# A change to a kernel

A Trainium2 kernel in raw Bass. Each change is traced through the code before it is run; then its result is given, and at the end why.

## The inputs

From the reference program:

~~~python
kernel_name = 'mk_seq_preln_d1_jaxref_r8_f7b0b5'
_drawn_inputs = setup_inputs
def setup_inputs(seed: int=0):
    np.random.seed(seed)
    _w = jnp.asarray
    def _L0_attn_setup():
        import jax, jax.numpy as jnp
        import numpy as np
        import math
        DIM, NHEAD, WINDOW = (128, 16, 128)
        DK = DIM // NHEAD
        key = jax.random.key(seed)
        k1, k2, k3 = jax.random.split(key, 3)
        x = jax.random.normal(k1, (4, 256, DIM), dtype=jnp.float32)
        w_qkv = jax.random.normal(k2, (3 * DIM, DIM), dtype=jnp.float32) * (1.0 / math.sqrt(DIM))
        w_proj = jax.random.normal(k3, (DIM, DIM), dtype=jnp.float32) * (1.0 / math.sqrt(DIM))
        return {'x': x, 'w_qkv': w_qkv, 'w_proj': w_proj}
    _L0_attn_in = _L0_attn_setup()
    def _L0_ffn_setup():
        import jax, jax.numpy as jnp
        import numpy as np
        TOPK = 8
        BN_EPS = 1e-05
        key = jax.random.key(seed)
        ks = jax.random.split(key, 5)
        b, n, d = (2, 128, 128)
        h, nk, kd = (8, 32, 128)
        ne = nk * nk
        scale = 0.02
        return {'inputs': jax.random.normal(ks[0], (b, n, d), jnp.float32), 'gamma': jnp.ones((d,), jnp.float32), 'beta': jnp.zeros((d,), jnp.float32), 'w_q': jax.random.normal(ks[1], (2 * h * kd, d), jnp.float32) * scale, 'keys': jax.random.normal(ks[2], (h, nk, 2, kd), jnp.float32) * scale, 'key_in': jax.random.normal(ks[3], (ne, d), jnp.float32) * scale, 'key_out': jax.random.normal(ks[4], (ne, d), jnp.float32) * scale}
    _L0_ffn_in = _L0_ffn_setup()
    _d = {'L0_attn_x': _L0_attn_in['x'], 'L0_attn_w_qkv': _L0_attn_in['w_qkv'], 'L0_attn_w_proj': _L0_attn_in['w_proj'], 'L0_ffn_gamma': _L0_ffn_in['gamma'], 'L0_ffn_beta': _L0_ffn_in['beta'], 'L0_ffn_w_q': _L0_ffn_in['w_q'], 'L0_ffn_keys': _L0_ffn_in['keys'], 'L0_ffn_key_in': _L0_ffn_in['key_in'], 'L0_ffn_key_out': _L0_ffn_in['key_out']}
    _x0 = _d['L0_attn_x']
    _d['L0_attn_x'] = jax.random.normal(jax.random.fold_in(jax.random.key(seed), 1), (16, 512, 128), dtype=_x0.dtype)
    del _x0
    return _d
def setup_inputs(seed=0):
    import zlib
    import numpy as np
    out = dict(_drawn_inputs(seed))
    spreads = {'L0_ffn_gamma': (1.0, 0.6), 'L0_ffn_beta': (0.0, 0.8)}
    factors = {'L0_ffn_w_q': 8.0, 'L0_ffn_keys': 8.0, 'L0_ffn_key_in': 8.0, 'L0_ffn_key_out': 8.0}
    for name, (base, spread) in spreads.items():
        noise = np.random.default_rng([zlib.crc32(name.encode()), seed]).standard_normal(out[name].shape)
        drawn = base * np.exp(spread * noise) if base else spread * noise
        out[name] = jnp.asarray(drawn.astype(out[name].dtype))
    for name, factor in factors.items():
        out[name] = (out[name] * factor).astype(out[name].dtype)
    return out
~~~

## The kernel

This version passes the check below. Parts that the changes do not touch are left out, as marked.

~~~python
from contextlib import ExitStack
import numpy as np
import concourse.bass as bass
from concourse import mybir
F32 = mybir.dt.float32
BF16 = mybir.dt.bfloat16
ACT = mybir.ActivationFunctionType
ALU = mybir.AluOpType
AX = mybir.AxisListType
P = 128
SEQS = 16
T = 512
TILES = T // P
# ... lines 14 to 28 stand in the diff
        return ctx.enter_context(nc.sbuf_tensor(name, shape, dt))
    def ps(name, shape, dt=F32):
        return ctx.enter_context(nc.psum_tensor(name, shape, dt))
    def sem(name):
        return ctx.enter_context(nc.semaphore(name))
    xs = x.rearrange("(s i p) c -> s p i c", i=TILES, p=P)
    x1s = x1_out.rearrange("(s i p) c -> s p i c", i=TILES, p=P)
    x2Ts = x2T_out.rearrange("c (s n) -> s c n", n=T)
    q_parts = nc.dram_tensor("q_parts", (3, P, T), BF16, kind="Internal").ap()
    k_parts = nc.dram_tensor("k_parts", (3, P, T), BF16, kind="Internal").ap()
    m_parts = nc.dram_tensor("m_parts", (3, H, T), BF16, kind="Internal").ap()
    wq = sb("wq", [P, 3 * P])
# ... lines 41 to 48 stand in the diff
    mv = sb("mv", [P, TILES, 2])
    ve = sb("ve", [P, TILES])
    half = sb("half", [P, TILES])
    rs = sb("rs", [P, TILES])
    xn = sb("xn", [P, TILES, P])
    xnT = [sb(f"xnT{b}", [P, T]) for b in range(2)]
    qp = sb("qp", [P, 3, T], BF16)
    kp = sb("kp", [P, 3, T], BF16)
    rq = sb("rq", [P, T])
    rk = sb("rk", [P, T])
    Q = [sb(f"Q{b}", [P, H, T], BF16) for b in range(2)]
    K = [sb(f"K{b}", [P, H, T], BF16) for b in range(2)]
    V = [sb(f"V{b}", [P, 2 * VSUB + SLOT_V]) for b in range(2)]
    mx = sb("mx", [P, H, TILES])
    mp = sb("mp", [HT, 3, P], BF16)
    rm = sb("rm", [HT, P])
    PT = sb("PT", [P, 8, SLOT_PT])
    U = [sb(f"U{b}", [P, 2, T]) for b in range(2)]
    rec = sb("rec", [P, 2, 2 * H])
    A = sb("A", [P, TILES, P])
    AT = sb("AT", [P, T])
    X1 = sb("X1", [P, TILES, P])
    t6 = sb("t6", [P, TILES, 6])
    tv = sb("tv", [P, TILES, 2])
    te = sb("te", [P, TILES])
    trs = sb("trs", [P, TILES])
    X2 = sb("X2", [P, TILES, P])
    X2T = sb("X2T", [P, T])
    SX = ps("SX", [P, 2, 256])
    SY = ps("SY", [P, 2, 512])
    TX = ps("TX", [P, 2, 256])
    TY = ps("TY", [P, 2, 512])
    PV = ps("PV", [P, T])
    MB = ps("MB", [P, TILES, P])
    names = ("waits_passed max_parts_stored memory_loaded keys_merged keys_copied consts_loaded "
             "v_pads_set k_ones_set x_variance x_rstd x_loaded xn_ready xn_turned xnT_ready q_product "
             "q_part1 q_rest q_part2 q_part3 k_product k_part1 k_rest k_part2 k_part3 v_product "
             "v_ready q_stored k_stored heads_0_7_loaded heads_8_15_loaded outer_scores inner_scores "
             "outer_maxima inner_maxima outer_scoresT inner_scoresT outer_exp inner_exp exp_masked "
             "values_product values_copied maxima_turned max_part1 max_rest max_part2 max_part3 "
             "max_rows_loaded att_turned att_normed attT_product attT_copied projected x1_ready "
             "x1_variance x1_rstd x2_ready x2_turned x2T_ready bn_stats_ready residual_loaded "
             "x1_stored x2T_stored x_stats x_means sums_inverted x1_stats x1_means first_loaded").split()
    S = {n: sem("a_" + n) for n in names}
    def steps(eng, do):
        for t in (-1, 0, 1):
            do(t, t)
        with eng.Fori(0, 6) as i:
            do(i * 2 + 2, 2)
# ... lines 98 to 105 stand in the diff
    def bank_free(pe, name, t, c):
        at = ORDER.index(name)
        for back in range(1, len(SHARED) + 1):
            j, dt = (at - back) % len(SHARED), -1 if back > at else 0
            _, _, off, sname, per, nth = SHARED[j]
            if 0 <= c + dt + off < SEQS:
                pe.wait_ge(S[sname], (t + dt + off) * per + nth)
                return
    def await_(eng, semaphore, count):
        eng.wait_ge(semaphore, count)
        eng.sem_inc(S["waits_passed"], 1)
    def v_slots(b):
        x = VSUB + SLOT_V // 2
        return V[b][:, 0:2 * x].rearrange("p (s x) -> p s x", s=2)[:, :, 0:VSUB].rearrange("p s (m w) -> p s m w", w=SLOT_V)
    block = ctx.enter_context(nc.Block())
# ... lines 121 to 127 stand in the diff
        sp.wait_ge(S["x_loaded"], 16)
        sp.dma_start(xin[1][:, :, :], xs[1]).then_inc(S["x_loaded"], 16)
        sp.wait_ge(S["x_loaded"], 32)
        for dst, src in [(WQF[:, :, :], w_q.rearrange("(g k) d -> k g d", k=P)), (KT[:, :], keysT)] + extra[1:]:
            sp.dma_start(dst, src).then_inc(S["memory_loaded"], 16)
# ... lines 133 to 150 stand in the diff
                    await_(sp, S["x1_ready"], t - 2)
                sp.dma_start(xres[:, :, :], xs[t - 2]).then_inc(S["residual_loaded"], 16)
            if 0 <= c - 1 < SEQS:
                await_(sp, S["max_part3"], (t - 1) * 2 + 2)
                shift_rows(t - 1, 1, (c - 1) % 2)
# ... lines 156 to 163 stand in the diff
                await_(sp, S["q_stored"], 16 * (t + 2))
                await_(sp, S["k_stored"], 16 * (t + 2))
                if c - 1 >= 0:
                    await_(sp, S["inner_scoresT"], (t - 1) * H + 8)
                if c >= 0 and c + 2 < SEQS:
                    sp.dma_start(xin[c % 2][:, :, :], xs[t + 2]).then_inc(S["x_loaded"], 16)
                if c <= 0:
                    sp.wait_ge(S["k_ones_set"], c + 2)
                back(t + 1, 0, (c + 1) % 2)
            if 0 <= c < SEQS:
                await_(sp, S["max_part3"], t * 2 + 1)
                shift_rows(t, 0, c % 2)
            if 0 <= c - 2 < SEQS:
                if c == SEQS + 1:
                    x1_first, x2T_first = first
                    sp.wait_ge(S["x1_stored"], 16)
# ... lines 180 to 182 left out
                await_(sp, S["x1_ready"], t - 1)
                sp.dma_start(x1s[t - 2], X1[:, :, :]).then_inc(S["x1_stored"], 16)
                await_(sp, S["x2T_ready"], t - 1)
                sp.dma_start(x2Ts[t - 2], X2T[:, :]).then_inc(S["x2T_stored"], 16)
            if 0 <= c + 1 < SEQS:
                if c - 1 >= 0:
                    await_(sp, S["inner_scoresT"], (t - 1) * H + 16)
                back(t + 1, 1, (c + 1) % 2)
        steps(sp, step)
        await_(sp, S["first_loaded"], 32)
        await_(sp, S["x1_stored"], 16 * SEQS)
        await_(sp, S["x2T_stored"], 16 * SEQS)
    @block.gpsimd
    def _(pool):
        nc.gpsimd.memset(half[:, :], -0.5).then_inc(S["v_pads_set"], 1)
        for b in range(2):
            nc.gpsimd.memset(V[b][:, :], 0.0).then_inc(S["v_pads_set"], 1)
        pool.wait_ge(S["v_pads_set"], 3)
        for b in range(2):
            nc.gpsimd.memset(v_slots(b)[:, :, :, DK:DK + 1], 1.0).then_inc(S["v_pads_set"], 1)
# ... lines 203 to 206 left out
        def step(t, c):
            for h in range(H):
# ... lines 209 to 211 left out
                if 0 <= c - 1 < SEQS:
                    pt = PT[:, h % 8, :]
                    y = pt[:, 512:1280].rearrange("p (j n) -> p j n", j=2)
                    await_(pool, S["outer_exp"], (t - 1) * H + h + 1)
                    mask(pt[:, 128:256], False, False).then_inc(S["exp_masked"], 1)
                    mask(pt[:, 256:384], False, True).then_inc(S["exp_masked"], 1)
# ... lines 218 to 224 stand in the diff
    @block.scalar
    def _(act):
        act.wait_ge(S["v_pads_set"], 5)
# ... lines 228 to 237 stand in the diff
                        act.wait_ge(S["v_product"], t)
                    nc.scalar.copy(xnT[1 - b][:, :].rearrange("p (i n) -> p i n", n=P), MB[:, :, :]).then_inc(S["xnT_ready"], 1)
                for hh, nm, src, dst, r, sc in ((5, "q", MB, qp, rq, DK ** -0.5), (7, "k", MB, kp, rk, 1.0)):
                    if h == hh and 0 <= c + 1 < SEQS:
                        act.wait_ge(S[nm + "_product"], t + 2)
                        if c >= 0:
                            act.wait_ge(S[nm + "_stored"], 16 * (t + 1))
                        nc.scalar.mul(dst[:, 0, :].rearrange("p (i n) -> p i n", n=P), src[:, :, :], sc).then_inc(S[nm + "_part1"], 1)
                    if h == hh + 1 and 0 <= c + 1 < SEQS:
                        act.wait_ge(S[nm + "_rest"], t + 2)
                        nc.scalar.copy(dst[:, 1, :], r[:, :]).then_inc(S[nm + "_part2"], 1)
                if h == 8 and c == -1:
                    act.wait_ge(S["keys_merged"], 1)
                    nc.scalar.copy(KM[:, :], MB[:, :, :].rearrange("p i n -> p (i n)")).then_inc(S["keys_copied"], 1)
                if h == 13 and 0 <= c < SEQS:
                    act.wait_ge(S["v_product"], t + 1)
                    if c >= 2:
# ... lines 255 to 261 stand in the diff
                        nc.scalar.copy(U[(c - ds_) % 2][:, g // 2, :], PV[:, :]).then_inc(S["values_copied"], 1)
                if h == 11 and 0 <= c - 2 < SEQS:
                    act.wait_ge(S["attT_product"], t - 1)
                    nc.scalar.copy(AT[:, :].rearrange("p (i n) -> p i n", n=P), MB[:, :, :]).then_inc(S["attT_copied"], 1)
                if h == 15 and 0 <= c - 2 < SEQS:
                    act.wait_ge(S["x2_turned"], t - 1)
                    if c - 2 >= 1:
# ... lines 269 to 291 stand in the diff
    @block.vector
    def _(dve):
        def stats(part, s, src, a6, av, ae, s1, s2, to):
            if part == 0:
                for i in range(TILES):
                    nc.vector.bn_stats(a6[:, i, :], src[:, i, :]).then_inc(s1, 1)
                return
            await_(dve, s1, (s + 1) * TILES)
            for i in range(TILES):
                nc.vector.bn_aggr(av[:, i, :], a6[:, i, :]).then_inc(s2, 1)
            dve.wait_ge(s2, (s + 1) * TILES)
            nc.vector.tensor_scalar(ae[:, :], av[:, :, 1], EPS, None, ALU.add).then_inc(to, 1)
        def norm(src, av, r, dst, to):
# ... lines 305 to 316 stand in the diff
                if 0 <= c < SEQS:
                    n = t * H + h + 1
                    dve.wait_ge(S["outer_scores"], n)
                    if h == 0 and c >= 1:
                        dve.wait_ge(S["maxima_turned"], t * 2 - 1)
# ... lines 322 to 333 stand in the diff
                if h == 1 and 0 <= c + 1 < SEQS:
                    stats(1, t + 1, xin[1 - b], st6, mv, ve, S["x_stats"], S["x_means"], S["x_variance"])
                if h == 3 and 0 <= c + 1 < SEQS:
                    dve.wait_ge(S["x_rstd"], t + 2)
                    if c >= 0:
# ... lines 339 to 448 stand in the diff
                    pe.transpose(MB[0:HT, 0, :], mx[:, 8:16, :].rearrange("p h i -> p (h i)"), idf[:, :]).then_inc(S["maxima_turned"], 1)
                if h == 9 and 0 <= c < SEQS:
                    bank_free(pe, "mt0", t, c)
                    pe.wait_ge(S["inner_maxima"], t * H + 8)
                    pe.transpose(MB[0:HT, 0, :], mx[:, 0:8, :].rearrange("p h i -> p (h i)"), idf[:, :]).then_inc(S["maxima_turned"], 1)
                if h == 4 and 0 <= c + 1 < SEQS:
                    bank_free(pe, "xnT", t, c)
                    pe.wait_ge(S["xn_ready"], t + 2)
                    for i in range(TILES):
                        o = pe.transpose(MB[:, i, :], xn[:, i, :], idf[:, :])
                    o.then_inc(S["xn_turned"], 1)
                if h == 5 and 0 <= c + 1 < SEQS:
                    bank_free(pe, "q", t, c)
                    pe.wait_ge(S["xnT_ready"], t + 2)
                    pe.matmul(MB[:, :, :], wq[:, 0:P], xnT[1 - b][:, :], start=True, stop=True).then_inc(S["q_product"], 1)
                if h == 7 and 0 <= c + 1 < SEQS:
                    bank_free(pe, "k", t, c)
                    pe.matmul(MB[:, :, :], wq[:, P:2 * P], xnT[1 - b][:, :], start=True, stop=True).then_inc(S["k_product"], 1)
                if h == 8 and c == -1:
                    pe.wait_ge(S["memory_loaded"], 16 * (2 + len(extra) - 1))
                    pe.wait_ge(S["k_rest"], 1)
# ... lines 470 to 480 left out
                for i, sl in enumerate(ASLOT):
                    if h == sl and 0 <= c - 2 < SEQS:
# ... lines 483 to 487 left out
                        o.then_inc(S["att_turned"], 1)
                if h == 11 and 0 <= c - 2 < SEQS:
                    bank_free(pe, "at", t, c)
                    for i in range(TILES):
                        o = pe.transpose(MB[:, i, :], A[:, i, :], idf[:, :])
                    o.then_inc(S["attT_product"], 1)
                if h == 12 and 0 <= c - 2 < SEQS:
                    bank_free(pe, "pj", t, c)
                    for i in range(TILES):
                        o = pe.matmul(MB[:, i, :], AT[:, i * P:(i + 1) * P], wp[:, :], start=True, stop=True)
                    o.then_inc(S["projected"], 1)
                if h == 15 and 0 <= c - 2 < SEQS:
                    bank_free(pe, "x2T", t, c)
                    pe.wait_ge(S["x2_ready"], t - 1)
                    for i in range(TILES):
# ... lines 503 to 512 stand in the diff
GN = GT * P
FH = 8
NK = 32
NE = NK * NK
BLK = NE // P
TOPK = 8
# ... lines 519 to 526 left out
def ffn(nc, ctx, x1, x2T, KM, key_in, key_out, gb, ident, bnst, first, out):
    def sb(name, shape, dt=F32):
        return ctx.enter_context(nc.sbuf_tensor(name, shape, dt))
    def ps(name, shape, dt=F32):
        return ctx.enter_context(nc.psum_tensor(name, shape, dt))
    def sem(name):
        return ctx.enter_context(nc.semaphore(name))
# ... lines 534 to 541 left out
    X2T = [first[1], sb("X2T1", [P, GN])]
    X1 = [first[0], sb("X11", [P, GT, P])]
# ... lines 544 to 546 left out
    SIM = [sb(f"SIM{b}", [P, 2, FH, NK]) for b in range(4)]
# ... lines 548 to 559 left out
    MB = ps("MB2", [P, GN])
# ... lines 561 to 567 left out
    S = {n: sem("f_" + n) for n in names}
# ... lines 569 to 576 left out
    def wait_pos(eng, s, v):
        if not isinstance(v, int) or v > 0:
            eng.wait_ge(s, v)
    def await_(eng, semaphore, count):
        eng.wait_ge(semaphore, count)
        eng.sem_inc(S["waits_passed"], 1)
    block = ctx.enter_context(nc.Block())
    @block.sync
    def _(sp):
        sp.sem_inc(S["x2T_loaded"], 16)
        sp.sem_inc(S["x1_loaded"], 16)
        def group(g, b, more):
            real = not (isinstance(g, int) and g == 0)
            if more:
                await_(sp, S["x2T_loaded"], (g + 1) * 16)
                if real:
                    await_(sp, S["bn_rows"], g)
                    await_(sp, S["expert_copied"], g * BLK)
                sp.dma_start(X2T[1 - b][:, :], x2Tg[g + 1]).then_inc(S["x2T_loaded"], 16)
            if real:
                store(g - 1, 1 - b)
            if more:
                await_(sp, S["x1_loaded"], (g + 1) * 16)
                sp.dma_start(X1[1 - b][:, :, :], x1g[g + 1]).then_inc(S["x1_loaded"], 16)
        def store(g, b):
            await_(sp, S["out_copied"], (g + 1) * GT)
            sp.dma_start(outg[g], OUT[b][:, :, :]).then_inc(S["out_stored"], 16)
            await_(sp, S["out_stored"], (g + 1) * 16)
        steps(sp, group)
        store(GROUPS - 1, 1)
    def pair_sums(eng, j, h, q):
        sx = SIM[q][:, 0, h, :].unsqueeze(2).broadcast_to([P, NK, NK])
        sy = SIM[q][:, 1, h, :].unsqueeze(1).broadcast_to([P, NK, NK])
        return eng.tensor_tensor(SUM[(q * FH + h) % RING][:, :].rearrange("p (i j) -> p i j", i=NK), sx, sy, ALU.add)
    def sum_buffer_free(eng, j, h):
        wait_pos(eng, S["weights_masked"], j * FH + h - RING + 1)
    @block.gpsimd
    def _(pool):
# ... lines 615 to 627 left out
    def _(act):
        def sim_copy(j, q):
            act.wait_ge(S["sim_product"], j + 1)
            nc.scalar.copy(SIM[q][:, :, :, :].rearrange("p a h k -> p (a h k)"), MB[:, :]).then_inc(S["sim_copied"], 1)
# ... lines 632 to 636 left out
        def o_copy(g, b, e):
            act.wait_ge(S["expert_product"], g * BLK + e + 1)
            nc.scalar.copy(GE[b][:, e, :], MB[:, :]).then_inc(S["expert_copied"], 1)
        def bnt(g, b):
            act.wait_ge(S["x2T_loaded"], (g + 1) * 16)
            nc.scalar.activation(BNT[b][:, :], X2T[b][:, :], ACT.Identity, scale=ab[:, 0:1], bias=ab[:, 1:2]).then_inc(S["bn_rows"], 1)
# ... lines 643 to 702 left out
    def _(dve):
# ... lines 704 to 713 left out
        def choose(part, j, r, q):
            if part == 0:
                await_(dve, S["sim_copied"], j + 1)
            if part < 4:
                for e in range(4 * part, 4 * part + 4):
                    to = M8X[q] if e < FH else M8Y[q]
# ... lines 720 to 722 left out
            if part == 4:
# ... lines 724 to 730 left out
                nc.vector.tensor_tensor(CD[:, :, 16:20], x[:, :, 4:8], y[:, :, 0:1].broadcast_to([P, FH, 4]), ALU.add).then_inc(S["candidates"], 1)
            if part == 5:
                await_(dve, S["candidates"], j + 1)
# ... lines 734 to 737 left out
                nc.vector.tensor_tensor(D8[:, :, :], TOP[q][:, :, :], CD[:, :, 0:1].broadcast_to([P, FH, TOPK]), ALU.subtract).then_inc(S["top_less_max"], 1)
            if part == 6:
                dve.wait_ge(S["top_exp"], j + 1)
                nc.vector.tensor_reduce(Z[:, :], E8[:, :, :], AX.X, ALU.add).then_inc(S["exp_sum"], 1)
            if part == 7:
                dve.wait_ge(S["log_sum"], j + 1)
                nc.vector.scalar_tensor_tensor(out=NB[q][:, :], in0=LZ[:, :], scalar=-1.0, in1=TOP[q][:, :, 0], op0=ALU.mult, op1=ALU.subtract).then_inc(S["bias_ready"], 1)
        dve.wait_ge(S["x2T_loaded"], 16)
        nc.vector.tensor_scalar(BNT[0][:, :], X2T[0][:, :], ab[:, 0:1], ab[:, 1:2], ALU.mult, ALU.add).then_inc(S["bn_rows"], 1)
        for part in range(8):
            choose(part, 0, 0, 0)
        def experts(j, g, b, k):
# ... lines 750 to 752 left out
            nc.vector.tensor_tensor(CT[k % 2][:, :, :], WT[:, :, :], GE[b][:, :, k * P:(k + 1) * P], ALU.mult).then_inc(S["experts_weighted"], 1)
        def group(g, b, more):
            for k in range(GT):
# ... lines 756 to 759 left out
                for h in range(FH):
# ... lines 761 to 767 left out
                    nc.vector.scalar_tensor_tensor(out=W[h % WRING][:, :], in0=SUM[(k * FH + h) % RING][:, :], scalar=TOP[q][:, h, TOPK - 1:TOPK],
                                                   in1=E[h % 2][:, :], op0=ALU.is_ge, op1=ALU.mult).then_inc(S["weights_masked"], 1)
# ... lines 770 to 772 left out
    def _(pe):
        def similar(j, b, k):
            pe.matmul(MB[:, :], BNT[b][:, k * P:(k + 1) * P], KM[:, :], start=True, stop=True).then_inc(S["sim_product"], 1)
        def o_block(b, e):
            pe.matmul(MB[:, :], key_in[:, e * P:(e + 1) * P], X2T[b][:, :], start=True, stop=True).then_inc(S["expert_product"], 1)
# ... lines 778 to 830 left out
def program(nc, x, w_qkvT, w_projT, ident, identb, band, w_q, keysT, key_inT, key_out, gb, out):
    x1 = nc.dram_tensor("x1", (SEQS * T, P), F32, kind="Internal").ap()
    x2T = nc.dram_tensor("x2T", (P, SEQS * T), F32, kind="Internal").ap()
    with ExitStack() as both:
        def sb(name, shape):
            return both.enter_context(nc.sbuf_tensor(name, shape, F32))
# ... lines 837 to 841 left out
        bnst = sb("bnst", [P, SEQS, 6])
        first = [sb("X1_first", [P, TILES, P]), sb("X2T_first", [P, T])]
        extra = [(idf[:, :], ident), (KI[:, :], key_inT), (KO[:, :, :], key_out), (GB[:, :], gb)]
        with ExitStack() as ctx:
            attention(nc, ctx, x, w_qkvT, w_projT, identb, band, w_q, keysT, idf, bnst, KM, extra, x1, x2T, first)
        with ExitStack() as ctx:
            ffn(nc, ctx, x1, x2T, KM, KI, KO, GB, idf, bnst, first, out)
def kernel(L0_attn_x, L0_attn_w_qkv, L0_attn_w_proj, L0_ffn_gamma, L0_ffn_beta, L0_ffn_w_q, L0_ffn_keys,
           L0_ffn_key_in, L0_ffn_key_out):
    import ml_dtypes
    import numpy as np
    import concourse.bacc as bacc
    from concourse.bass_utils import run_bass_kernel_spmd
    w = np.asarray(L0_attn_w_qkv).reshape(3, P, P)
    dh = [w[n].reshape(H, DK, P).transpose(1, 0, 2).reshape(P, P) for n in range(2)]
# ... lines 857 to 869 stand in the diff
        "key_out": np.asarray(L0_ffn_key_out).reshape(BLK, P, P).transpose(1, 0, 2),
        "gb": np.stack([np.asarray(L0_ffn_gamma), np.asarray(L0_ffn_beta)], axis=1),
    }
    arrays = {name: np.ascontiguousarray(a) for name, a in arrays.items()}
    nc = bacc.Bacc("TRN2", target_bir_lowering=False, num_devices=1)
    args = {name: nc.dram_tensor("in_" + name, a.shape, mybir.dt.from_np(a.dtype), kind="ExternalInput").ap()
            for name, a in arrays.items()}
    out = nc.dram_tensor("out_0", (SEQS * T, P), F32, kind="ExternalOutput").ap()
    program(nc, out=out, **args)
    ran = run_bass_kernel_spmd(nc, [{"in_" + name: a for name, a in arrays.items()}], core_ids=[0])
    return ran.results[0]["out_0"].reshape(SEQS, T, P)
~~~

## The check

Each version is built for the chip and then run in the instruction-level simulator with its race detector on. The run must end, and the outputs must be finite and agree with the reference within bounds. A version can fail by a data race, a semaphore race, a deadlock, NaN or inf, wrong values, a read of memory that it has not written, or a refusal by the build. The simulator fills memory that was never written with NaN and refuses most reads of bytes that still belong to an earlier tile.

## Change 1, to the kernel above

~~~diff
--- before.py
+++ after.py
@@ -14,15 +14,17 @@
 H = 16
 DK = P // H
 EPS = 1e-5
-TERMS = 9
-KQ = TERMS * DK
+TERMS = ((0, 3), (1, 2), (2, 1))
+KQ = DK * sum(n for _, n in TERMS)
 SHIFT = 3
+HALF = P // 2
+LOADS = 16 * 2 * sum(1 + n for _, n in TERMS)
 HT = H // 2 * TILES
 TWO_ONES = float(np.array([0x3F803F80], np.uint32).view(np.float32)[0])
 SLOT_V = 32
 SLOT_PT = 1280
-VSLOT = ((6, 1), (10, 1), (14, 1), (2, 2))
-ASLOT = (3, 8)
+VSLOT = ((4, 1), (8, 1), (12, 1), (0, 2))
+ASLOT = (6, 8)
 VSUB = TILES * H // 2 * SLOT_V
 def attention(nc, ctx, x, w_qkvT, w_projT, identb, band, w_q, keysT, idf, bnst, KM, extra, x1_out, x2T_out, first):
     def sb(name, shape, dt=F32):
@@ -41,8 +43,8 @@
     wp = sb("wp", [P, P])
     WQF = sb("WQF", [P, 2 * FH, P])
     KT = sb("KT", [P, 2 * FH * NK])
-    idb = sb("idb", [P, P], BF16)
-    bandb = sb("bandb", [P, 2 * P], BF16)
+    idb = sb("idb", [P, 2, P], BF16)
+    bandb = sb("bandb", [P, 2, 3 * P], BF16)
     xin = [sb(f"xin{b}", [P, TILES, P]) for b in range(2)]
     xres = sb("xres", [P, TILES, P])
     st6 = sb("st6", [P, TILES, 6])
@@ -98,8 +100,8 @@
             do(i * 2 + 3, 3)
         for t in (14, 15, 16, 17):
             do(t, t)
-    SHARED = [(1, "mt1", -1, "max_rest", 2, 2), (3, "att0", -2, "att_normed", 2, 1), (4, "xnT", 1, "xnT_ready", 1, 1),
-              (5, "q", 1, "q_rest", 1, 1), (7, "k", 1, "k_rest", 1, 1), (8, "att1", -2, "att_normed", 2, 2),
+    SHARED = [(1, "mt1", -1, "max_rest", 2, 2), (4, "xnT", 1, "xnT_ready", 1, 1), (5, "q", 1, "q_rest", 1, 1),
+              (6, "att0", -2, "att_normed", 2, 1), (7, "k", 1, "k_rest", 1, 1), (8, "att1", -2, "att_normed", 2, 2),
               (9, "mt0", 0, "max_rest", 2, 1), (11, "at", -2, "attT_copied", 1, 1),
               (12, "pj", -2, "x1_ready", 1, 1), (13, "v", 0, "v_ready", 1, 1), (15, "x2T", -2, "x2T_ready", 1, 1)]
     ORDER = [n for _, n, *_ in SHARED]
@@ -121,7 +123,7 @@
     @block.sync
     def _(sp):
         sp.dma_start(xin[0][:, :, :], xs[0]).then_inc(S["x_loaded"], 16)
-        for dst, src in ((wq[:, :], w_qkvT), (wp[:, :], w_projT), (idb[:, :], identb), (bandb[:, :], band)):
+        for dst, src in ((wq[:, :], w_qkvT), (wp[:, :], w_projT), (idb[:, :, :], identb), (bandb[:, :, :], band)):
             sp.dma_start(dst, src).then_inc(S["consts_loaded"], 16)
         for dst, src in extra[:1]:
             sp.dma_start(dst, src).then_inc(S["consts_loaded"], 16)
@@ -133,18 +135,19 @@
         def back(t, half_, b):
             hs = slice(8 * half_, 8 * half_ + 8)
             to = S["heads_0_7_loaded"] if half_ == 0 else S["heads_8_15_loaded"]
-            for a in range(3):
-                sp.dma_start(K[b][24 * a:24 * a + 24, hs, :],
-                             k_parts.rearrange("a (d h) n -> (a d) h n", h=H)[:, hs, :]).then_inc(to, 16)
-                for e in range(3):
-                    r = 24 * a + 8 * e
-                    sp.dma_start(Q[b][r:r + 8, hs, :],
-                                 q_parts[a].rearrange("(d h) n -> d h n", h=H)[:, hs, :]).then_inc(to, 16)
+            for r in (0, HALF):
+                for e, n in TERMS:
+                    sp.dma_start(K[b][r:r + DK * n, hs, :],
+                                 k_parts[0:n].rearrange("a (d h) n -> (a d) h n", h=H)[:, hs, :]).then_inc(to, 16)
+                    for a in range(n):
+                        sp.dma_start(Q[b][r + DK * a:r + DK * a + DK, hs, :],
+                                     q_parts[e].rearrange("(d h) n -> d h n", h=H)[:, hs, :]).then_inc(to, 16)
+                    r += DK * n
         def shift_rows(t, half_, b):
             hs = slice(8 * half_, 8 * half_ + 8)
             sp.dma_start(m_parts[:, hs, :].rearrange("r h (i n) -> (h i) r n", n=P), mp[:, :, :]).then_inc(S["max_parts_stored"], 16)
             await_(sp, S["max_parts_stored"], 16 * (2 * t + half_ + 1))
-            sp.dma_start(Q[b][KQ:KQ + 3, hs, :], m_parts[:, hs, :]).then_inc(S["max_rows_loaded"], 16)
+            sp.dma_start(Q[b][HALF + KQ:HALF + KQ + SHIFT, hs, :], m_parts[:, hs, :]).then_inc(S["max_rows_loaded"], 16)
         def step(t, c):
             if 0 <= c - 2 < SEQS:
                 if c - 3 >= 0:
@@ -156,8 +159,8 @@
             if 0 <= c + 1 < SEQS:
                 await_(sp, S["q_part3"], t + 2)
                 if c >= 0:
-                    await_(sp, S["heads_0_7_loaded"], 16 * 12 * (t + 1))
-                    await_(sp, S["heads_8_15_loaded"], 16 * 12 * (t + 1))
+                    await_(sp, S["heads_0_7_loaded"], LOADS * (t + 1))
+                    await_(sp, S["heads_8_15_loaded"], LOADS * (t + 1))
                 sp.dma_start(q_parts.rearrange("a p n -> p a n"), qp[:, :, :]).then_inc(S["q_stored"], 16)
                 await_(sp, S["k_part3"], t + 2)
                 sp.dma_start(k_parts.rearrange("a p n -> p a n"), kp[:, :, :]).then_inc(S["k_stored"], 16)
@@ -218,7 +221,7 @@
                     await_(pool, S["inner_exp"], (t - 1) * H + h + 1)
                     mask(y[:, :, 0:128], True, True).then_inc(S["exp_masked"], 1)
                     mask(y[:, :, 256:384], True, False).then_inc(S["exp_masked"], 1)
-                if h == 13 and 0 <= c - 2 < SEQS:
+                if h == 14 and 0 <= c - 2 < SEQS:
                     pool.wait_ge(S["x1_variance"], t - 1)
                     nc.gpsimd.tensor_tensor(trs[:, :], te[:, :], half[:, :], ALU.pow).then_inc(S["x1_rstd"], 1)
         steps(pool, step)
@@ -228,10 +231,25 @@
         def step(t, c):
             b = c % 2
             for h in range(H):
+                if 0 <= c - 1 < SEQS:
+                    pt = PT[:, h % 8, :]
+                    n = (t - 1) * H + h + 1
+                    act.wait_ge(S["outer_scoresT"], n)
+                    if h >= 8:
+                        act.wait_ge(S["values_product"], (t - 1) * 4 + (h - 8) // 4 + 1)
+                    elif c - 1 >= 1:
+                        act.wait_ge(S["values_product"], (t - 2) * 4 + 2 + h // 4 + 1)
+                    nc.scalar.activation(pt[:, 0:512], TX[:, :, :].rearrange("p j n -> p (j n)"), ACT.Exp).then_inc(S["outer_exp"], 1)
+                    act.wait_ge(S["inner_scoresT"], n)
+                    nc.scalar.activation(pt[:, 512:1280].rearrange("p (j n) -> p j n", j=2), TY[:, :, 0:384], ACT.Exp).then_inc(S["inner_exp"], 1)
                 if h == 1 and 0 <= c - 1 < SEQS:
-                    shift(t - 1, 2)
+                    shift_part1(t - 1, 2)
+                if h == 2 and 0 <= c - 1 < SEQS:
+                    shift_part2(t - 1, 2)
                 if h == 9 and 0 <= c < SEQS:
-                    shift(t, 1)
+                    shift_part1(t, 1)
+                if h == 10 and 0 <= c < SEQS:
+                    shift_part2(t, 1)
                 if h == 4 and 0 <= c + 1 < SEQS:
                     act.wait_ge(S["xn_turned"], t + 2)
                     if c - 1 >= 0:
@@ -255,7 +273,7 @@
                         act.wait_ge(S["values_product"], (t - 1) * 4)
                     nc.scalar.copy(v_slots(b)[:, :, :, 0:DK], MB[:, :, :].rearrange("p (s i) (m d) -> p s (i m) d", s=2, d=DK)).then_inc(S["v_ready"], 1)
                 for g, (sl, ds_) in enumerate(VSLOT):
-                    if g % 2 and h == sl and 0 <= c - ds_ < SEQS:
+                    if g % 2 and h == sl + 3 and 0 <= c - ds_ < SEQS:
                         act.wait_ge(S["values_product"], (t - ds_) * 4 + g + 1)
                         if c - ds_ >= 2:
                             act.wait_ge(S["att_turned"], (t - ds_ - 1) * 2)
@@ -269,23 +287,13 @@
                         act.wait_ge(S["x2T_stored"], 16 * (t - 2))
                         act.wait_ge(S["bn_stats_ready"], t - 2)
                     nc.scalar.copy(X2T[:, :].rearrange("p (i n) -> p i n", n=P), MB[:, :, :]).then_inc(S["x2T_ready"], 1)
-                if 0 <= c - 1 < SEQS:
-                    pt = PT[:, h % 8, :]
-                    n = (t - 1) * H + h + 1
-                    act.wait_ge(S["outer_scoresT"], n)
-                    if h >= 8:
-                        act.wait_ge(S["values_product"], (t - 1) * 4 + (h - 8) // 4 + 1)
-                    elif c - 1 >= 1:
-                        act.wait_ge(S["values_product"], (t - 2) * 4 + 2 + h // 4 + 1)
-                    nc.scalar.activation(pt[:, 0:512], TX[:, :, :].rearrange("p j n -> p (j n)"), ACT.Exp).then_inc(S["outer_exp"], 1)
-                    act.wait_ge(S["inner_scoresT"], n)
-                    nc.scalar.activation(pt[:, 512:1280].rearrange("p (j n) -> p j n", j=2), TY[:, :, 0:384], ACT.Exp).then_inc(S["inner_exp"], 1)
-        def shift(s, nth):
+        def shift_part1(s, nth):
             act.wait_ge(S["maxima_turned"], s * 2 + nth)
             prev = (s * 2 + nth - 1)
             if not isinstance(prev, int) or prev >= 1:
                 act.wait_ge(S["max_rows_loaded"], prev * 16)
             nc.scalar.mul(mp[:, 0, :], MB[0:HT, 0, :], -1.0).then_inc(S["max_part1"], 1)
+        def shift_part2(s, nth):
             act.wait_ge(S["max_rest"], s * 2 + nth)
             nc.scalar.copy(mp[:, 1, :], rm[:, :]).then_inc(S["max_part2"], 1)
         steps(act, step)
@@ -305,12 +313,54 @@
             for i in range(TILES):
                 o = nc.vector.tensor_scalar(dst[:, i, :], src[:, i, :], av[:, i, 0:1], r[:, i:i + 1], ALU.subtract, ALU.mult)
             o.then_inc(to, 1)
-        def shift(s, nth):
+        def shift_rest(s, nth):
             dve.wait_ge(S["max_part1"], s * 2 + nth)
             nc.vector.scalar_tensor_tensor(out=rm[:, :], in0=MB[0:HT, 0, :], scalar=-1.0, in1=mp[:, 0, :],
                                            op0=ALU.mult, op1=ALU.subtract).then_inc(S["max_rest"], 1)
+        def shift_part3(s, nth):
             dve.wait_ge(S["max_part2"], s * 2 + nth)
             nc.vector.tensor_tensor(mp[:, 2, :], rm[:, :], mp[:, 1, :], ALU.subtract).then_inc(S["max_part3"], 1)
+        def x2_stats(t):
+            dve.wait_ge(S["x2T_ready"], t + 1)
+            nc.vector.bn_stats(bnst[:, t, :] if isinstance(t, int) else bnst[:, bass.ds(t, 1), :].rearrange("p o n -> p (o n)"), X2T[:, :]).then_inc(S["bn_stats_ready"], 1)
+        def between(t, c, h):
+            if h == 2 and 0 <= c - 1 < SEQS:
+                shift_rest(t - 1, 2)
+            if h == 3 and 0 <= c - 1 < SEQS:
+                shift_part3(t - 1, 2)
+            if h == 10 and 0 <= c < SEQS:
+                shift_rest(t, 1)
+            if h == 11 and 0 <= c < SEQS:
+                shift_part3(t, 1)
+            for hh, nm, dst, r, sc in ((5, "q", qp, rq, DK ** -0.5), (7, "k", kp, rk, 1.0)):
+                if h == hh + 1 and 0 <= c + 1 < SEQS:
+                    dve.wait_ge(S[nm + "_part1"], t + 2)
+                    nc.vector.scalar_tensor_tensor(out=r[:, :].rearrange("p (i n) -> p i n", n=P), in0=MB[:, :, :], scalar=sc,
+                                                   in1=dst[:, 0, :].rearrange("p (i n) -> p i n", n=P),
+                                                   op0=ALU.mult, op1=ALU.subtract).then_inc(S[nm + "_rest"], 1)
+                if h == hh + 2 and 0 <= c + 1 < SEQS:
+                    dve.wait_ge(S[nm + "_part2"], t + 2)
+                    nc.vector.tensor_tensor(dst[:, 2, :], r[:, :], dst[:, 1, :], ALU.subtract).then_inc(S[nm + "_part3"], 1)
+            for i, sl in enumerate(ASLOT):
+                if h == sl + 1 and 0 <= c - 2 < SEQS:
+                    n = (t - 2) * 2 + i + 1
+                    dve.wait_ge(S["att_turned"], n)
+                    hv = MB[:, :, :].rearrange("p g (h e) -> p (g h) e", e=SLOT_V // 2)
+                    nc.vector.reciprocal(rec[:, i, :], hv[:, :, DK]).then_inc(S["sums_inverted"], 1)
+                    dve.wait_ge(S["sums_inverted"], n)
+                    nc.vector.tensor_tensor(A[:, 2 * i:2 * i + 2, :].rearrange("p i (h d) -> p (i h) d", d=DK), hv[:, :, 0:DK],
+                                            rec[:, i, :].unsqueeze(2).broadcast_to([P, 2 * H, DK]), ALU.mult).then_inc(S["att_normed"], 1)
+            if h == 13 and 0 <= c - 2 < SEQS:
+                dve.wait_ge(S["projected"], t - 1)
+                dve.wait_ge(S["residual_loaded"], 16 * (t - 1))
+                if c - 2 >= 1:
+                    dve.wait_ge(S["x1_stored"], 16 * (t - 2))
+                nc.vector.tensor_tensor(X1[:, :, :], MB[:, :, :], xres[:, :, :], ALU.add).then_inc(S["x1_ready"], 1)
+            if h == 15 and 0 <= c - 2 < SEQS:
+                dve.wait_ge(S["x1_rstd"], t - 1)
+                norm(X1, tv, trs, X2, S["x2_ready"])
+            if h == 1 and 0 <= c - 3 < SEQS:
+                x2_stats(t - 3)
         def step(t, c):
             b = c % 2
             for h in range(H):
@@ -322,12 +372,10 @@
                     if h == 8 and c >= 1:
                         dve.wait_ge(S["maxima_turned"], t * 2)
                     nc.vector.tensor_reduce(mx[:, h, 0:4:3], SX[:, :, :], AX.X, ALU.max).then_inc(S["outer_maxima"], 1)
-                    dve.wait_ge(S["inner_scores"], n)
+                between(t, c, h)
+                if 0 <= c < SEQS:
+                    dve.wait_ge(S["inner_scores"], 2 * n)
                     nc.vector.tensor_reduce(mx[:, h, 1:3], SY[:, :, 0:384], AX.X, ALU.max).then_inc(S["inner_maxima"], 1)
-                if h == 1 and 0 <= c - 1 < SEQS:
-                    shift(t - 1, 2)
-                if h == 9 and 0 <= c < SEQS:
-                    shift(t, 1)
                 if h == 0 and 0 <= c + 1 < SEQS:
                     dve.wait_ge(S["x_loaded"], 16 * (t + 2))
                     stats(0, t + 1, xin[1 - b], st6, mv, ve, S["x_stats"], S["x_means"], S["x_variance"])
@@ -339,110 +387,97 @@
                         dve.wait_ge(S["xn_turned"], t + 1)
                     norm(xin[1 - b], mv, rs, xn, S["xn_ready"])
                 if c == -1 and h in (4, 7):
-                    both = K[0 if h == 4 else 1][64:P, :, :].rearrange("p h n -> p (h n)").bitcast(F32)
+                    both = K[0 if h == 4 else 1][HALF:P, :, :].rearrange("p h n -> p (h n)").bitcast(F32)
                     nc.vector.memset(both, TWO_ONES).then_inc(S["k_ones_set"], 1)
-                for hh, nm, dst, r, sc in ((5, "q", qp, rq, DK ** -0.5), (7, "k", kp, rk, 1.0)):
-                    if h == hh and 0 <= c + 1 < SEQS:
-                        dve.wait_ge(S[nm + "_part1"], t + 2)
-                        nc.vector.scalar_tensor_tensor(out=r[:, :].rearrange("p (i n) -> p i n", n=P), in0=MB[:, :, :], scalar=sc,
-                                                       in1=dst[:, 0, :].rearrange("p (i n) -> p i n", n=P),
-                                                       op0=ALU.mult, op1=ALU.subtract).then_inc(S[nm + "_rest"], 1)
-                    if h == hh + 1 and 0 <= c + 1 < SEQS:
-                        dve.wait_ge(S[nm + "_part2"], t + 2)
-                        nc.vector.tensor_tensor(dst[:, 2, :], r[:, :], dst[:, 1, :], ALU.subtract).then_inc(S[nm + "_part3"], 1)
-                for i, sl in enumerate(ASLOT):
-                    if h == sl and 0 <= c - 2 < SEQS:
-                        n = (t - 2) * 2 + i + 1
-                        dve.wait_ge(S["att_turned"], n)
-                        hv = MB[:, :, :].rearrange("p g (h e) -> p (g h) e", e=SLOT_V // 2)
-                        nc.vector.reciprocal(rec[:, i, :], hv[:, :, DK]).then_inc(S["sums_inverted"], 1)
-                        dve.wait_ge(S["sums_inverted"], n)
-                        nc.vector.tensor_tensor(A[:, 2 * i:2 * i + 2, :].rearrange("p i (h d) -> p (i h) d", d=DK), hv[:, :, 0:DK],
-                                                rec[:, i, :].unsqueeze(2).broadcast_to([P, 2 * H, DK]), ALU.mult).then_inc(S["att_normed"], 1)
-                if h == 12 and 0 <= c - 2 < SEQS:
-                    dve.wait_ge(S["projected"], t - 1)
-                    dve.wait_ge(S["residual_loaded"], 16 * (t - 1))
-                    if c - 2 >= 1:
-                        dve.wait_ge(S["x1_stored"], 16 * (t - 2))
-                    nc.vector.tensor_tensor(X1[:, :, :], MB[:, :, :], xres[:, :, :], ALU.add).then_inc(S["x1_ready"], 1)
                 if h == 13 and 0 <= c - 2 < SEQS:
                     dve.wait_ge(S["x1_ready"], t - 1)
                     stats(0, t - 2, X1, t6, tv, te, S["x1_stats"], S["x1_means"], S["x1_variance"])
+                if h == 14 and 0 <= c - 2 < SEQS:
                     stats(1, t - 2, X1, t6, tv, te, S["x1_stats"], S["x1_means"], S["x1_variance"])
-                if h == 14 and 0 <= c - 2 < SEQS:
-                    dve.wait_ge(S["x1_rstd"], t - 1)
-                    norm(X1, tv, trs, X2, S["x2_ready"])
-            if 0 <= c - 2 < SEQS:
-                dve.wait_ge(S["x2T_ready"], t - 1)
-                nc.vector.bn_stats(bnst[:, t - 2, :] if isinstance(t, int) else bnst[:, bass.ds(t - 2, 1), :].rearrange("p o n -> p (o n)"), X2T[:, :]).then_inc(S["bn_stats_ready"], 1)
+            if c == SEQS + 1:
+                x2_stats(t - 2)
         steps(dve, step)
     @block.tensor
     def _(pe):
         pe.wait_ge(S["consts_loaded"], 80)
         pe.wait_ge(S["v_pads_set"], 5)
-        HI, LO = bandb[:, 0:P], bandb[:, P:2 * P]
-        def scores(t, c, h):
-            b, n = c % 2, t * H + h + 1
-            if h == 0:
-                pe.wait_ge(S["heads_0_7_loaded"], 192 * (t + 1))
-            if h == 8:
-                pe.wait_ge(S["heads_8_15_loaded"], 192 * (t + 1))
-            def tile(out, i, k0, k1, clear=True):
-                pe.matmul(out, Q[b][0:KQ, h, i * P:(i + 1) * P], K[b][0:KQ, h, k0 * P:k1 * P],
+        ROWS_A, ROWS_B = slice(0, HALF), slice(HALF, P)
+        def heads(t, c, h):
+            scores, scoresT = 0 <= c < SEQS, 0 <= c - 1 < SEQS
+            n, m = t * H + h + 1, (t - 1) * H + h + 1
+            q, k, qT, kT = Q[c % 2], K[c % 2], Q[(c - 1) % 2], K[(c - 1) % 2]
+            def tile(out, r, i, k0, k1, clear=True):
+                pe.matmul(out, q[r:r + KQ, h, i * P:(i + 1) * P], k[r:r + KQ, h, k0 * P:k1 * P],
                           start=clear, stop=False, skip_group_check=True)
-            def outside(out, band_):
-                return pe.matmul(out, idb[:, :], band_, start=False, stop=True, skip_group_check=True)
-            if c > 0 or h > 0:
-                pe.wait_ge(S["outer_maxima"], n - 1)
-            tile(SX[:, 0, :], 0, 0, 2)
-            tile(SX[:, 1, :], 3, 2, 4, False)
-            outside(SX[:, :, :].rearrange("p j n -> p (j n)")[:, P:3 * P], bandb[:, :]).then_inc(S["outer_scores"], 1)
-            if c > 0 or h > 0:
-                pe.wait_ge(S["inner_maxima"], n - 1)
-            for n, i in enumerate((1, 2)):
-                tile(SY[:, n, 0:3 * P], i, i - 1, i + 2)
-                outside(SY[:, n, 0:P], LO)
-                o = outside(SY[:, n, 2 * P:3 * P], HI)
-            o.then_inc(S["inner_scores"], 1)
-        def scoresT(t, c, h):
-            s = t - 1
-            b, n = (c - 1) % 2, s * H + h + 1
-            R = KQ + SHIFT
-            if h == 0:
-                pe.wait_ge(S["max_rows_loaded"], 32 * s + 16)
-            if h == 8:
-                pe.wait_ge(S["max_rows_loaded"], 32 * s + 32)
-            def tile(out, j, q0, q1):
-                return pe.matmul(out[:, 0:(q1 - q0) * P], K[b][0:R, h, j * P:(j + 1) * P], Q[b][0:R, h, q0 * P:q1 * P],
+            def outside(out, rows, low, band_):
+                return pe.matmul(out, idb[rows, low, :], bandb[rows, low, band_], start=False, stop=True, skip_group_check=True)
+            def tileT(out, j, q0, q1):
+                r = slice(HALF, HALF + KQ + SHIFT)
+                return pe.matmul(out[:, 0:(q1 - q0) * P], kT[r, h, j * P:(j + 1) * P], qT[r, h, q0 * P:q1 * P],
                                  start=True, stop=True, skip_group_check=True)
-            if c > 1 or h > 0:
-                pe.wait_ge(S["outer_exp"], n - 1)
-            tile(TX[:, 0, :], 0, 0, 2)
-            tile(TX[:, 1, :], 3, 2, 4).then_inc(S["outer_scoresT"], 1)
-            if c > 1 or h > 0:
-                pe.wait_ge(S["inner_exp"], n - 1)
-            tile(TY[:, 0, :], 1, 0, 3)
-            tile(TY[:, 1, :], 2, 1, 4).then_inc(S["inner_scoresT"], 1)
+            if scores and h == 0:
+                pe.wait_ge(S["heads_0_7_loaded"], LOADS * (t + 1))
+            if scores and h == 8:
+                pe.wait_ge(S["heads_8_15_loaded"], LOADS * (t + 1))
+            if scoresT and h == 0:
+                pe.wait_ge(S["max_rows_loaded"], 32 * (t - 1) + 16)
+            if scoresT and h == 8:
+                pe.wait_ge(S["max_rows_loaded"], 32 * (t - 1) + 32)
+            sx = SX[:, :, :].rearrange("p j n -> p (j n)")
+            if scores:
+                if c > 0 or h > 0:
+                    pe.wait_ge(S["outer_maxima"], n - 1)
+                tile(SX[:, 0, :], 0, 0, 0, 2)
+            if scoresT:
+                if c > 1 or h > 0:
+                    pe.wait_ge(S["outer_exp"], m - 1)
+                tileT(TX[:, 0, :], 0, 0, 2)
+            if scores:
+                tile(SX[:, 1, :], 0, 3, 2, 4, False)
+            if scoresT:
+                tileT(TX[:, 1, :], 3, 2, 4).then_inc(S["outer_scoresT"], 1)
+            if scores:
+                outside(sx[:, P:P + 192], ROWS_A, 0, slice(0, 192))
+            if scoresT:
+                if c > 1 or h > 0:
+                    pe.wait_ge(S["inner_exp"], m - 1)
+                tileT(TY[:, 0, :], 1, 0, 3)
+            if scores:
+                outside(sx[:, P + HALF:3 * P], ROWS_A, 1, slice(HALF, 2 * P)).then_inc(S["outer_scores"], 1)
+            if scoresT:
+                tileT(TY[:, 1, :], 2, 1, 4).then_inc(S["inner_scoresT"], 1)
+            if scores:
+                if c > 0 or h > 0:
+                    pe.wait_ge(S["inner_maxima"], n - 1)
+                tile(SY[:, 0, 0:3 * P], 0, 1, 0, 3)
+                tile(SY[:, 1, 0:3 * P], HALF, 2, 1, 4)
+                for low in range(2):
+                    for i, rows in enumerate((ROWS_A, ROWS_B)):
+                        ends = SY[:, i, :].rearrange("p (a n) -> p a n", n=2 * P)[:, :, 0:P]
+                        o = outside(ends, rows, low, slice(P, 3 * P))
+                        if low:
+                            o.then_inc(S["inner_scores"], 1)
         SPAN = [(0, 0, 2), (512, 0, 3), (896, 1, 4), (256, 2, 4)]
-        def values(s, c, g):
+        def values(s, c, g, j):
             b = c % 2
-            pe.wait_ge(S["exp_masked"], (s * H + 4 * g + 4) * 4)
-            if g == 0:
+            if j == 0:
+                pe.wait_ge(S["exp_masked"], (s * H + 4 * g + 4) * 4)
+            if j == 0 and g == 0:
                 pe.wait_ge(S["v_ready"], s + 1)
-            if g % 2 == 0 and (c > 0 or g > 0):
+            if j == 0 and g % 2 == 0 and (c > 0 or g > 0):
                 pe.wait_ge(S["values_copied"], s * 2 + g // 2)
-            for j, (at, q0, q1) in enumerate(SPAN):
-                for e in range(4):
-                    h, slot = 4 * g + e, g % 2 * VSUB + (j * 8 + g // 2 * 4 + e) * SLOT_V
-                    o = pe.matmul(PV[32 * e:32 * e + 32, q0 * P:q1 * P], V[b][:, slot:slot + SLOT_V],
-                                  PT[:, h % 8, at:at + (q1 - q0) * P], start=(j == 0 and g % 2 == 0), stop=(j == 3 and g % 2 == 1),
-                                  skip_group_check=True)
-            o.then_inc(S["values_product"], 1)
+            at, q0, q1 = SPAN[j]
+            for e in range(4):
+                h, slot = 4 * g + e, g % 2 * VSUB + (j * 8 + g // 2 * 4 + e) * SLOT_V
+                o = pe.matmul(PV[32 * e:32 * e + 32, q0 * P:q1 * P], V[b][:, slot:slot + SLOT_V],
+                              PT[:, h % 8, at:at + (q1 - q0) * P], start=(j == 0 and g % 2 == 0), stop=(j == 3 and g % 2 == 1),
+                              skip_group_check=True)
+            if j == 3:
+                o.then_inc(S["values_product"], 1)
         def step(t, c):
             b = c % 2
             for h in range(H):
-                if 0 <= c < SEQS:
-                    scores(t, c, h)
+                heads(t, c, h)
                 if h == 1 and 0 <= c - 1 < SEQS:
                     bank_free(pe, "mt1", t, c)
                     pe.wait_ge(S["inner_maxima"], t * H)
@@ -503,10 +538,8 @@
                         o = pe.transpose(MB[:, i, :], X2[:, i, :], idf[:, :])
                     o.then_inc(S["x2_turned"], 1)
                 for g, (sl, ds_) in enumerate(VSLOT):
-                    if h == sl and 0 <= c - ds_ < SEQS:
-                        values(t - ds_, c - ds_, g)
-                if 0 <= c - 1 < SEQS:
-                    scoresT(t, c, h)
+                    if sl <= h < sl + 4 and 0 <= c - ds_ < SEQS:
+                        values(t - ds_, c - ds_, g, h - sl)
         steps(pe, step)
 GROUPS = 16
 GT = 4
@@ -857,13 +890,15 @@
     by_sub = np.arange(P).reshape(2, 2, 4, DK).transpose(1, 0, 2, 3).reshape(P)
     by_tile = np.arange(P).reshape(2, 2, 4, DK).transpose(0, 2, 1, 3).reshape(P)
     keep = np.arange(P)[None, :] >= np.arange(P)[:, None]
+    high, low = np.where(keep.T, 0, -1e30), np.where(keep, 0, -1e30)
+    band = np.concatenate([high, low, high], axis=1)
     arrays = {
         "x": np.asarray(L0_attn_x).reshape(SEQS * T, P),
         "w_qkvT": np.concatenate([dh[0].T, dh[1].T, w[2].T[:, by_sub]], axis=1),
         "w_projT": np.asarray(L0_attn_w_proj).T[by_tile],
         "ident": np.eye(P, dtype=np.float32),
-        "identb": np.eye(P, dtype=np.float32).astype(ml_dtypes.bfloat16),
-        "band": np.concatenate([np.where(keep.T, 0, -1e30), np.where(keep, 0, -1e30)], axis=1).astype(ml_dtypes.bfloat16),
+        "identb": np.tile(np.eye(P, dtype=np.float32).reshape(2, P // 2, P).transpose(1, 0, 2), (2, 1, 1)).astype(ml_dtypes.bfloat16),
+        "band": np.tile(band.reshape(2, P // 2, 3 * P).transpose(1, 0, 2), (2, 1, 1)).astype(ml_dtypes.bfloat16),
         "w_q": np.asarray(L0_ffn_w_q),
         "keysT": np.asarray(L0_ffn_keys).transpose(3, 2, 0, 1).reshape(P, 2 * FH * NK),
         "key_inT": np.asarray(L0_ffn_key_in).T,
~~~

### Trace

1. Hunks in order.
- Constants: `TERMS` becomes pairs, `KQ` = 8*6 = 48, `HALF` = 64, `LOADS` = 16*2*(4+3+2) = 288. `VSLOT` and `ASLOT` move.
- `idb` becomes [P,2,P] and `bandb` [P,2,384]. `SHARED` puts att0 after q. The constant loads follow the new shapes.
- `back` loads two copies of the rows, at 0 and 64. `shift_rows` goes to Q rows 112..114. The SP waits use `LOADS`.
- Pool's `x1_rstd` moves to h == 14.
- ACT does its exps first, `shift` is split over two heads, and odd-g PV copies move to `sl + 3`.
- DVE gets `shift_rest`, `shift_part3`, `x2_stats` and `between`. The `inner_scores` wait becomes 2n, the K memset starts at 64, and the trailing bn_stats block is removed.
- PE's `heads` interleaves row halves over SX, SY, TX, TY. `values` is spread over four heads.
- Host: `identb` and `band` are re-laid out.

2. Load counts. Each `back` call issues, per r, 4+3+2 = 9 DMAs, so 18 in all, which is 288 = `LOADS`. PE waits `LOADS * (t + 1)`, and SP waits the same total before storing the next parts. `k_parts[0:n]` merges (a d) with strides P*T = 8*H*T, which is regular. These counts agree.

3. Do the operand rows exist? Scores read rows 0:48 or 64:112, all loaded by `back`. `tileT` reads 64:115. K rows 112..114 come from the memset of `K[...][HALF:P]`, ordered by `k_ones_set`, and Q rows 112..114 come from `shift_rows`. Start partitions 0 and 64 are legal row positions. The three dropped product terms are near 2^-24 relative, which is no concern.

4. Could two row tiles meet in one PSUM bank? The Trainium skill's PSUM page says writes from different row tiles of one tiling mode into one bank × quadrant collide. SX (one 2 KiB bank) is written only from rows 0..63, while TX and both TY banks are written only from 64 up. `SY[:, 0]` takes `r=0` and ROWS_A, and `SY[:, 1]` takes `HALF` and ROWS_B, in separate banks. No bank mixes halves.

5. Band values. For identity rows k < 64, `high` is nonzero at columns k+1..127 and `low` at 128..128+k-1, below 192, so `slice(0, 192)` covers them. For k >= 64 the nonzeros lie in 65..254, inside `slice(HALF, 2 * P)`. SY's `ends` are columns 0:128 and 256:384, fed by [low, high], as before. `SX[:, 1, :]` without a clear lands on bits cleared by the first SX tile. The values are right.

6. `inner_scores` rises twice per head (i = 0 and 1 at low = 1). DVE waits `2 * n`, and the next SY write waits `inner_maxima` n-1. Head 0 of t = 0 waits 2, met by both. Balanced.

7. Can the new slots wait in a circle? `between(h)` precedes the inner reduce of h, and PE's `heads(h+1)` needs that reduce, so `between(h)` may use only PE jobs up to h. q is produced at PE 5, scaled at ACT 5 and finished by `q_rest` at DVE 6. att0 turns at PE 6 and is normed at DVE 7, and PE 7's k waits on that. `k_rest` is DVE 8, att1 is PE 8 then DVE 9, and mt0 is PE 9, ACT 9, DVE 10. Then at 11, pj 12 and DVE 13 follow. Pool 14 follows DVE 14's variance, and `norm` is DVE 15. Values g0 run at heads 4..7, and ACT's exp of head 8 wants g0. g1 ends at 11 and head 12 wants it. g3 ends at 3 of the following step and head 4 wants it. None of these slots closes a circle.

8. `x2_stats` formerly ran at the end of every step under `0 <= c - 2 < SEQS`. It now runs under `if h == 1 and 0 <= c - 3 < SEQS`. What is c inside the loop? `steps` calls `do(i * 2 + 2, 2)` and `do(i * 2 + 3, 3)` for i in 0..5. So even t = 2, 4, ..., 12 all carry c = 2, for which `c - 3` is -1 and the block is not emitted. Odd t = 3, 5, ..., 13 carry c = 3 and call `x2_stats(t - 3)`.

9. By hand:
- t = 2: none, and none is due.
- t = 3: `x2_stats(0)`, `bn_stats_ready` = 1.
- t = 4 (c = 2): sequence 1 is due, but nothing runs. The count stays 1.
- t = 5 (c = 3): `x2_stats(2)` waits `x2T_ready` 3, which is met by ACT at t = 4. The count becomes 2.

Sequences 1, 3, 5, 7 and 9 never get statistics; t = 14 resumes with sequence 11.

10. Does anyone wait on the true total? ACT at h == 15 has `if c - 2 >= 1:` and then `act.wait_ge(S["bn_stats_ready"], t - 2)`. This is emitted for c = 3 and not for c = 2.
- At t = 3 it wants 1 and has 1.
- At t = 4 there is no wait.
- At t = 5 it wants 3 and the count is 2.

The old code had made 3 by the end of step 4.

11. Can a third increment arrive later? DVE goes on to t = 6 (c = 2, no statistics), so the next `x2_stats` is at t = 7, h = 1. ACT is held after the exps of head 15 in step 5. PE at t = 6, h = 0 finds `outer_exp` satisfied. At h = 1 it waits `outer_exp` for head 0, which sits behind ACT's blocked wait. PE issues no further scores, DVE stops at `outer_scores` for head 1 of t = 6, and t = 7 is never reached. ACT, PE and DVE wait in a ring on every schedule.

12. Remaining places. The last call under `c == SEQS + 1` covers sequence 15, and h = 1 of t = 17 covers 14, so the tail is complete. The unwritten `bnst` rows would reach the second phase as never-written memory, but that phase starts after this one. Some V, mask and att lines are left out, and nothing here rests on them. The SBUF growth is 1.25 KiB per partition.

13. Weighing: the row split, bands and slot moves hold. The deferred statistics use a c offset that the loop's representative values 2 and 3 do not support. That leaves `bn_stats_ready` one short at t = 5, certain on every schedule and ahead of any unwritten `bnst` read. The forecast is a hang in the sixth sequence step.

Verdict before the run: it deadlocks (chance of passing: 3 in 100).

### Result

The version deadlocked.

~~~text
DeadlockException: Deadlock detected!
simulate(): machine quiescent with 33 timeline(s) still parked — deadlock:
  core 0 I-1985: parked on SemWait { wait: SyncWait { sync_type: semaphore, id: 158, ant_name: Some("a_bn_stats_ready"), wait_mode: sem_ge_reg, wait_value: None, wait_reg: Some("Activation_tmp_1627") }, receive_overhead_ns: 8 }
  core 0 I-2579: parked on SemWait { wait: SyncWait { sync_type: semaphore, id: 130, ant_name: Some("a_outer_scores"), wait_mode: sem_ge_reg, wait_value: None, wait_reg: Some("DVE_tmp_2576") }, receive_overhead_ns: 7 }
  core 0 I-3982: parked on SemWait { wait: SyncWait { sync_type: semaphore, id: 136, ant_name: Some("a_outer_exp"), wait_mode: sem_ge_reg, wait_value: None, wait_reg: Some("PE_tmp_3979") }, receive_overhead_ns: 29 }
[cut]
~~~

## Trying a fix

Steps 8 to 11 found it: I-1985 is parked on `a_bn_stats_ready`, I-2579 (DVE) on `a_outer_scores`, I-2582-style guesses aside, PE's register on `a_outer_exp`. Every loop body must carry c >= 3; moving the loop's start keeps the deferral, unlike restoring the step-end statistics.

~~~diff
--- before.py
+++ after.py
@@ -94,10 +94,10 @@
     S = {n: sem("a_" + n) for n in names}
     def steps(eng, do):
-        for t in (-1, 0, 1):
+        for t in (-1, 0, 1, 2):
             do(t, t)
-        with eng.Fori(0, 6) as i:
-            do(i * 2 + 2, 2)
+        with eng.Fori(0, 5) as i:
             do(i * 2 + 3, 3)
-        for t in (14, 15, 16, 17):
+            do(i * 2 + 4, 4)
+        for t in (13, 14, 15, 16, 17):
             do(t, t)
     SHARED = [(1, "mt1", -1, "max_rest", 2, 2), (4, "xnT", 1, "xnT_ready", 1, 1), (5, "q", 1, "q_rest", 1, 1),
~~~

The loop now covers t = 3 to 12 with c = 3 and 4, of matching parity, so `x2_stats(t - 3)` runs in every step from 3 and reaches t - 2 before ACT's head 15. Waits formerly dropped at c = 2, such as `x1_stored` and those in `bank_free`, now appear on even steps; their counts come from the step before. Two more unrolled bodies and left-out lines that test c are the remaining risk, together with a race hidden by the hang. Chance of passing: 80 in 100.

The patched version passed the check.

The run bears out the patch, in the simulator alone, not on a chip. It cures the fault, keeps the deferral and gives up only two more unrolled bodies. "I-2582-style" names an instruction that the printed lines do not show. "must carry c >= 3" holds only for the guard as written. "those in `bank_free`" is one wait: mt1's, earlier on `v_ready`. "from the step before" fails for the odd-g copy with `ds_` 2, whose `att_turned` count is two steps old, and for ACT's `bn_stats_ready` wait, whose last increment comes at head 1 of the same step. Left-out lines were only weighed as a risk.

## Why change 1 failed

The rule comes from the code: nearly all guards and buffer parity use c, while sequence numbers and counts use t. A loop body's stand-in c must therefore give each guard the answer that every t of that body needs. Before the change `0 <= c - 2 < SEQS` held at both 2 and 3, so every trip made its statistics. A chip would hang too (not run): the Trainium skill's page Debugging Trainium Hangs names unsatisfiable semaphore waits as a cause of hangs.

The trace in hindsight. The forecast was right, and steps 8 to 11 decided it. Recounting confirms 288 for `LOADS`, the skipped sequences 1, 3, 5, 7 and 9, and 1.25 KiB of growth. The patched version's pass settles, for the simulator, the doubts of steps 2 to 7 on loads, bands, row halves and slots; it settles nothing about the chip. The unwritten `bnst` rows of step 12, a consequence of the same guard, are absent from the patched version. Step 12 goes too far in saying that nothing rests on the left-out lines: step 7's finding of no circle for att0 and att1 depends on what the left-out PE lines 483 to 487 wait for, and only the patched version's pass settles that, for the simulator.

To carry over. When a guard changes, as when work is deferred by one more step, in a loop that builds its body with a stand-in c, evaluate each new guard at every stand-in value, and move the peeled trips or rewrite the guard if the trips of a body need another answer than its stand-in gives. Then count the semaphore over the first trips against its waiter.
